# A change to a kernel

A Trainium2 kernel in raw Bass for eight cores. Each change is traced through the code before it is run; then its result is given, and at the end why.

## The inputs

From the reference program:

~~~python
kernel_name = 'mk_decoder_preln_d1_seqx_r4_e43b97'
~~~

The reference program's inputs, by name, type and shape, before any split over the cores:

~~~text
x: float32 [16, 112, 512]
ctx_2048: float32 [16, 375, 512]
mask_BxS2_ik0: int32 [16, 375]
L0_attn_Wq: float32 [512, 512]
L0_attn_Wk: float32 [512, 512]
L0_attn_Wv: float32 [512, 512]
L0_attn_Wo: float32 [512, 512]
L0_attn_Wdown: float32 [32, 32]
L0_attn_Wup: float32 [32, 32]
L0_xattn_Wq: float32 [512, 512]
L0_xattn_bq: float32 [512]
L0_xattn_Wk: float32 [512, 512]
L0_xattn_bk: float32 [512]
L0_xattn_Wv: float32 [512, 512]
L0_xattn_bv: float32 [512]
L0_xattn_Wo: float32 [512, 512]
L0_xattn_bo: float32 [512]
L0_xattn_ln_gamma: float32 [512]
L0_xattn_ln_beta: float32 [512]
L0_xattn_residual_scale: float32 []
L0_ffn_W1: float32 [2048, 512]
L0_ffn_W2: float32 [512, 2048]
L0_ffn_W3: float32 [2048, 512]
~~~

## The kernel

This version passes the check below. Parts that the changes do not touch are left out, as marked.

~~~python
import math
from contextlib import ExitStack
import concourse.bass as bass
from concourse import mybir
F32 = mybir.dt.float32
F32R = mybir.dt.float32r
I32 = mybir.dt.int32
ALU = mybir.AluOpType
ACT = mybir.ActivationFunctionType
AX_X = mybir.AxisListType.X
CORES = 8
B, T, D = 16, 112, 512
NB = B // CORES
S = 375
H, DH = 16, 32
F = 2048
P = 128
KC = D // P
HQ = P // DH
PT = NB * T
QT = HQ * T
KT = 3
KP = S // KT
SE = S + 1
EPS = 1e-5
SCALE = float(DH) ** -0.5
CLIP = 50.0
TOP, BOTTOM = math.exp(CLIP), math.exp(-CLIP)
HC = 256
CHUNKS = F // HC
FT = F // P
HSCALE = float(F) ** -0.5
W2T = 4
PIECES = FT // W2T
UNITS = NB * HQ
TILES = NB * KT
TS = 5
ITEMS = [(j, c) for j, chunks in ((0, range(TS)), (1, range(TS - 1)), (0, range(TS, CHUNKS)), (1, range(TS - 1, CHUNKS))) for c in chunks]
LEVELS = [(width, j, n) for block in range(2) for j in range(NB)
          for width, n in ((2, 2 * block), (2, 2 * block + 1), (4, block)) + ((8, 0),) * block]
QUADS = (0, 2, 1, 3)
SLOT = {"wk": 7, "wv": 1, "ctx0": 2, "xk": 3, "ctx1": 4, "wo": 6, "xv": 5, "xo": 0, "f0": 1, "f1": 3, "f2": 6, "f3": 2, "f4": 7, "f5": 4,
        "f6": 5, "f7": 0, "g0": 1, "g1": 3, "g2": 6, "g3": 2}
SPLITS = list(SLOT)
SLOTS = 8
FREE = {"xq": (("k_ready", 2),), "xo": (("q_ready", 2),), "f0": (("v_ready", 2),), "f1": (("ck_ready", 8),), "f2": (("y1_ready", 2),),
        "f3": (("cv_ready", 3),), "f4": (("cq_ready", 2),), "f5": (("cv_ready", 6),), "f6": (("cv_ready", 6),),
        "f7": (("y2_ready", 2),), "g0": (("rows_ready", TS + 1),), "g1": (("rows_ready", TS + 2),),
        "g2": (("rows_ready", TS + 3),), "g3": (("rows_ready", TS + 4),)}
LATE_HI = {2: (("f5", 0),), 3: (("f5", 1),), 4: (("f6", 0),), 5: (("f6", 1),), 6: (("f7", 0), ("f7", 1)), 7: (("g0", 0),), 8: (("g0", 1),),
           9: (("g1", 0), ("g1", 1)), 10: (("g2", 0),), 11: (("g2", 1),), 12: (("g3", 0),), 13: (("g3", 1),)}
LATE_LO = {2: (("f5", 0),), 3: (("f5", 1),), 4: (("f6", 0),), 5: (("f6", 1),), 6: (("f7", 0), ("f7", 1)), 7: (("g0", 0),), 8: (("g0", 1),),
           9: (("g1", 0),), 11: (("g1", 1), ("g2", 0)), 12: (("g2", 1),)}
ROW_PARTS = ("wo",)
WARM = (15, 1, 3)
def split_count(name, half):
    return 2 * SPLITS.index(name) + half + 1
def level_count(width, j, n):
    return 2 * LEVELS.index((width, j, n)) + 2
def f32(ap):
    return ap.bitcast(F32)
def three_pass(pe, out, w, m, start, stop, **kind):
    pe.matmul(out, w[0], m[0], start=start, stop=False, **kind)
    pe.matmul(out, w[0], m[1], start=False, stop=False, **kind)
    return pe.matmul(out, w[1], m[0], start=False, stop=stop, **kind)
def both(pair, *index):
    return [part[index] for part in pair]
SEMS = ("zeroed padded ones_done consts_done ident_in diag_in had_in small_in wide_in bo_in "
        "stats_done aggr_done veps_done rstd_done xn_done xt_ready x32_done wq_hi wq_lo xt_hi_done xt_lo_done "
        "folds_ready folds_done split_hi split_lo "
        "k_ready ks_done q_ready qraw_done qf_ready qs_done v_ready v_done "
        "ck_ready ck_done cv_ready cv_done "
        "sc_ready mx_done sub_done exp_done sum_done rtotal_done norm_done pt_ready pt_done av_ready oraw_done "
        "of_ready ot_hi_done ot_lo_done y1_ready x1_done "
        "cq_ready q2_done cs_ready clip_done cexp_done cav_ready "
        "rz_done on_done bo_done cot_hi cot_lo y2_ready ystats_done yaggr_done ysc_step yg_done xb_done x2_done "
        "mask_step rs_step gamma_done rows_ready rsilu_done rhf_done turned ht_done hd_ready odd_done near_step "
        "fly_step hid_hi_done hid_lo_done y3_ready out_ready out_done").split()
def build(nc, dram):
    with ExitStack() as scope:
        home = {}
        cursor = [nc.sbuf_base]
        def sb(name, shape, dt=F32):
            home[name] = -(-cursor[0] // 32) * 32
            cursor[0] = home[name] + 4 * math.prod(shape[1:])
            return nc.alloc_sbuf_tensor_at(name, shape, dt, offset=home[name])
        def over(name, first, at, shape, dt=F32):
            return nc.alloc_sbuf_tensor_at(name, shape, dt, offset=home[first] + 4 * at)
        def sem(name):
            return scope.enter_context(nc.semaphore(name))
        s = {n: sem(n) for n in SEMS}
        x_in = [sem(f"x_in_{j}") for j in range(NB)]
        arrived = {(n, h): sem(f"in_{n}_{h}") for n in SPLITS + ["xq"] for h in range(2)}
        wq_in = [sem(f"in_wq_{c}") for c in range(KC)]
        slots = [[sb(f"slot{n}_{part}", [P, KC * D], F32R) for part in ("hi", "lo")] for n in range(SLOTS)]
        raw = [over(f"raw{n}", f"slot{n}_lo", 0, [P, KC * D]) for n in range(SLOTS)]
        xq = raw[7][:].rearrange("p (c d) -> p c d", c=KC)
        x = sb("x", [T, NB, D])
        xn = sb("xn", [T, NB, D])
        xt = [sb(f"xt_{part}", [P, KC, PT], F32R) for part in ("hi", "lo")]
        ident = sb("ident", [P, P])
        had = sb("had", [P, P])
        fold_q, fold_v = sb("fold_q", [P, P]), sb("fold_v", [P, P])
        gamma, beta = sb("gamma", [T, D]), sb("beta", [T, D])
        bv = sb("bv", [KP, D])
        ones = sb("ones", [KP, T])
        eps, minus_half = sb("eps", [P, NB]), sb("minus_half", [P, NB])
        bq, bk = sb("bq", [P, KC]), sb("bk", [P, KC])
        mask, maskf, bound = sb("mask", [KP, TILES], I32), sb("maskf", [KP, TILES]), sb("bound", [KP, TILES])
        rs, rs2 = sb("rs", [P, 1]), sb("rs2", [P, 1])
        st, mv = sb("st", [T, NB, 6]), sb("mv", [T, NB, 2])
        veps, rstd = sb("veps", [T, NB]), sb("rstd", [T, NB])
        yst, ymv, ysc = sb("yst", [T, NB, 6]), sb("ymv", [T, NB, 2]), sb("ysc", [T, NB, 2])
        mx = sb("mx", [T, 2, KC])
        total, rtotal = sb("total", [T, 2, KC]), sb("rtotal", [T, 2, KC])
        fence, fence_act = sb("fence", [1, 1]), sb("fence_act", [1, 1])
        stage = sb("stage", [P, 13888])
        k2 = stage[:, 0:NB * KC * SE].rearrange("p (j c s) -> p j c s", j=NB, c=KC)
        v2 = stage[0:KP, 3008:3008 + TILES * D].rearrange("p (j k d) -> p j k d", j=NB, k=KT)
        x32 = stage[:, 6080:6080 + KC * PT].rearrange("p (c n) -> p c n", c=KC)
        q2 = stage[:, 6976:6976 + KC * PT].rearrange("p (c n) -> p c n", c=KC)
        oraw = stage[:, 6976:6976 + NB * QT].rearrange("p (j n) -> p j n", j=NB)
        ks, qs, qraw = (stage[:, at:at + KC * PT].rearrange("p (c n) -> p c n", c=KC) for at in (7872, 8768, 9664))
        e = stage[0:T, 9664:9664 + 4 * QT].rearrange("t (b c q) -> t b c q", b=4, c=KC)
        e2 = stage[0:KP, 7872:7872 + 2 * HQ * QT].rearrange("p (b h n) -> p b h n", b=2, h=HQ)
        pt = stage[0:T, 11456:11456 + 2 * QT].rearrange("t (b n) -> t b n", b=2)
        down_bd, up_bd = stage[:, 11456:11456 + P], stage[:, 11456 + P:11456 + 2 * P]
        v = stage[0:T, 12352:12352 + NB * D].rearrange("t (j d) -> t j d", j=NB)
        rz = stage[:, 12352:12352 + 2 * PT].rearrange("p (b h t) -> p b h t", b=2, h=2)
        on = stage[:, 12800:12800 + 2 * PT].rearrange("p (b h t) -> p b h t", b=2, h=2)
        bo = stage[0:T, 13376:13376 + D]
        fly = [stage[:, n * FT * PT:(n + 1) * FT * PT].rearrange("p (f t) -> p f t", f=FT) for n in range(2)]
        hid = [over("hid_hi", "stage", 2 * FT * PT, [P, FT, PT], F32R), over("hid_lo", "stage", FT * PT, [P, FT, PT], F32R)]
        rows_h = stage[0:T, 10752:10752 + 2 * HC].rearrange("t (i n) -> t i n", n=HC)
        gs = stage[0:T, 11264:11264 + 2 * HC].rearrange("t (b n) -> t b n", b=2)
        ht = stage[:, 11776:11776 + 2 * PT].rearrange("p (b n) -> p b n", b=2)
        bank = [scope.enter_context(nc.psum_tensor(f"bank{n}", [P, 512], F32)) for n in range(8)]
        def out_bank(j, pair):
            return bank[4 + 2 * j + pair]
        def weight(name):
            return [part[:].rearrange("p (c d) -> p c d", c=KC) for part in slots[SLOT[name]]]
        def context(n):
            return [part[:, 0:KC * SE].rearrange("p (c s) -> p c s", c=KC) for part in slots[SLOT[f"ctx{n}"]]]
        def chunk(c):
            return [part[:].rearrange("p (two c d) -> p c two d", two=2, c=KC) for part in slots[SLOT[f"f{c}"]]]
        def halves(name, half):
            src = raw[SLOT[name]]
            if name[:3] == "ctx":
                r = slice(2 * half, 2 * half + 2)
                return [a[:, 0:KC * SE].rearrange("p (c s) -> p c s", c=KC)[:, r, 0:S] for a in [src] + slots[SLOT[name]]]
            r = slice(half * KC * D // 2, (half + 1) * KC * D // 2)
            return [a[:, r] for a in [src] + slots[SLOT[name]]]
        block = scope.enter_context(nc.Block())
        @block.sync
        def _(sp):
            def load(name, parts=range(2)):
                for sem_name, value in FREE.get(name, ()):
                    sp.wait_ge(s[sem_name], value)
                for half in parts:
                    if name in ROW_PARTS:
                        src = dram[name].rearrange("(h r) (m n) -> r h m n", h=HQ, m=KC)
                        dst = raw[SLOT[name]][:].rearrange("p (h n) -> p h n", h=HQ)
                        two = slice(2 * half, 2 * half + 2)
                        for mt in range(KC):
                            sp.dma_start(dst[DH * mt:DH * (mt + 1), two], src[:, two, mt]).then_inc(arrived[name, half], 16)
                    elif name[:3] == "ctx":
                        src = dram[name].rearrange("p (c s) -> p c s", c=KC)[:, 2 * half:2 * half + 2]
                        sp.dma_start(halves(name, half)[0], src).then_inc(arrived[name, half], 16)
                    else:
                        n = KC * D // 2
                        dst = raw[7 if name == "xq" else SLOT[name]][:, half * n:(half + 1) * n]
                        sp.dma_start(dst, dram[name][:, half * n:(half + 1) * n]).then_inc(arrived[name, half], 16)
            for j in range(NB):
                sp.dma_start(x[:, j], dram["x"][:, j]).then_inc(x_in[j], 16)
            for c in range(KC):
                if c:
                    sp.wait_ge(x_in[c // 2], 16)
                sp.dma_start(raw[0][:, c * D:(c + 1) * D], dram["wq"][:, c * D:(c + 1) * D]).then_inc(wq_in[c], 16)
            turns = [(name, half) for name in ("wk", "wv", "ctx0", "xk") for half in range(2)]
            landed = wq_in + [arrived[turn] for turn in turns]
            for n, (name, half) in enumerate(turns):
                sp.wait_ge(landed[n], 16)
                load(name, (half,))
            for dst, name in ((bq[:], "bq"), (bk[:], "bk"), (mask[:], "mask")):
                sp.dma_start(dst, dram[name]).then_inc(s["small_in"], 16)
            sp.dma_start(rs[:], dram["rs"].to_broadcast([P, 1])).then_inc(s["small_in"], 16)
            load("ctx1")
            load("wo")
            load("xv")
            sp.dma_start(bv[:], dram["bv"].to_broadcast([KP, D])).then_inc(s["wide_in"], 16)
            load("xq")
            load("xo")
            sp.dma_start(bo, dram["bo"].to_broadcast([T, D])).then_inc(s["bo_in"], 16)
            sp.dma_start(had[:], dram["had"]).then_inc(s["had_in"], 16)
            sp.dma_start(gamma[:], dram["gamma"].to_broadcast([T, D])).then_inc(s["wide_in"], 16)
            sp.dma_start(beta[:], dram["beta"].to_broadcast([T, D])).then_inc(s["wide_in"], 16)
            for name in SPLITS[SPLITS.index("f0"):]:
                load(name)
            for n, (j, d) in enumerate(((0, slice(0, D)), (1, slice(0, HC)), (1, slice(HC, D)))):
                sp.wait_ge(s["out_ready"], n + 1)
                sp.dma_start(dram["out"][j][:, d], x[:, j, d]).then_inc(s["out_done"], 16)
            sp.wait_ge(s["out_done"], 16 * 3)
        @block.gpsimd
        def _(pool):
            inverted = [0]
            def inverse_deviation(r, j):
                inverted[0] += 1
                pool.wait_ge(s["aggr_done"], NB * r + j + 1)
                pool.tensor_tensor(veps[:, j:j + 1], mv[:, j, 1:2], eps[0:T, j:j + 1], ALU.add).then_inc(s["veps_done"], 1)
                pool.wait_ge(s["veps_done"], inverted[0])
                pool.tensor_tensor(rstd[:, j:j + 1], veps[:, j:j + 1], minus_half[0:T, j:j + 1], ALU.pow).then_inc(s["rstd_done"], 1)
            def normalise(u):
                pool.wait_ge(s["rtotal_done"], u + 1)
                pool.tensor_tensor(e[:, u % 4], e[:, u % 4], rtotal[:, u % 2].unsqueeze(2).to_broadcast([T, KC, T]),
                                   ALU.mult).then_inc(s["norm_done"], 1)
            def delta_scale(j):
                pool.wait_ge(s["yaggr_done"], j + 1)
                pool.tensor_scalar(ysc[:, j, 0:1], ymv[:, j, 1:2], rs2[0:T], EPS, ALU.mult, ALU.add).then_inc(s["ysc_step"], 1)
                pool.wait_ge(s["ysc_step"], 2 * j + 1)
                pool.tensor_tensor(ysc[:, j, 1:2], ysc[:, j, 0:1], minus_half[0:T, 0:1], ALU.pow).then_inc(s["ysc_step"], 1)
            def add_beta(j):
                pool.tensor_tensor(x[:, j], x[:, j], beta[:], ALU.add).then_inc(s["xb_done"], 1)
            pool.memset(ones[:], 1.0).then_inc(s["ones_done"], 1)
            pool.memset(down_bd, 0.0).then_inc(s["zeroed"], 1)
            pool.memset(up_bd, 0.0).then_inc(s["zeroed"], 1)
            pool.memset(eps[:], EPS).then_inc(s["consts_done"], 1)
            pool.memset(minus_half[:], -0.5).then_inc(s["consts_done"], 1)
            for n in range(NB):
                for part in context(n):
                    pool.memset(f32(part[:, :, S:SE]), 0.0).then_inc(s["padded"], 1)
            pool.wait_ge(s["consts_done"], 2)
            for j in range(NB):
                inverse_deviation(0, j)
            for u in range(UNITS):
                normalise(u)
            pool.wait_ge(s["wide_in"], 48)
            pool.wait_ge(s["rs_step"], 2)
            pool.tensor_scalar(gamma[:], gamma[:], rs[0:T], None, ALU.mult).then_inc(s["gamma_done"], 1)
            for j in range(NB):
                inverse_deviation(1, j)
            for j in range(NB):
                pool.wait_ge(s["xn_done"], NB + j + 1)
                add_beta(j)
            for j in range(NB):
                delta_scale(j)
                inverse_deviation(2, j)
        @block.tensor
        def _(pe):
            def split_ready(name, half=None):
                pe.wait_ge(s["split_lo"], split_count(name, 1 if half is None else half))
            def multiply_ones(times):
                for _ in range(times):
                    pe.matmul(bank[4][0:T, 0:T], ones[:], ones[:], start=True, stop=True)
            def transpose_x(r, j, out):
                pe.wait_ge(s["xn_done"], NB * r + j + 1)
                for c in range(KC):
                    last = pe.transpose(out[:, c * T:(c + 1) * T], xn[:, j, c * P:(c + 1) * P], ident[0:T, 0:T])
                last.then_inc(s["xt_ready"], 1)
            def project(name, mts, out, ready):
                w = [part[:].rearrange("p (c d) -> p c d", c=KC) for part in slots[0 if name == "wq" else SLOT[name]]]
                for c in range(KC):
                    if name == "wq":
                        pe.wait_ge(s["wq_lo"], c + 1)
                    elif mts[0] == 0 and c % 2 == 0:
                        split_ready(name, c // 2)
                    for low in range(2):
                        if name == "wq" and c == 0:
                            pe.wait_ge(s["xt_lo_done" if low else "xt_hi_done"], NB)
                        for o, mt in enumerate(mts):
                            at, m = out[o // 2][:, o % 2 * PT:(o % 2 + 1) * PT], slice(mt * P, (mt + 1) * P)
                            first, done = c == 0 and low == 0 and o % 2 == 0, c == KC - 1 and low == 1
                            last = pe.matmul(at, w[0][:, c, m], xt[low][:, c], start=first, stop=done, skip_group_check=True)
                            if not low:
                                pe.matmul(at, w[1][:, c, m], xt[0][:, c], start=False, stop=False, skip_group_check=True)
                            if done and o % 2:
                                last.then_inc(s[ready], 1)
            def cross_query(j, out):
                for half in range(2):
                    pe.wait_ge(arrived["xq", half], 16)
                for mt in range(KC):
                    for c in range(KC):
                        last = pe.matmul(out[:, mt * T:(mt + 1) * T], xq[:, c, mt * P:(mt + 1) * P], x32[:, c, j * T:(j + 1) * T],
                                         start=c == 0, stop=c == KC - 1)
                last.then_inc(s["cq_ready"], 1)
            def rows(name, j, out):
                w = weight(name)
                for c in range(KC):
                    last = three_pass(pe, out, both(xt, slice(None), c, slice(j * T, (j + 1) * T)), both(w, slice(None), c), c == 0, c == KC - 1)
                return last
            def context_keys(n, mt):
                w, ctx, out = weight("xk"), context(n), bank[4 + mt % 2]
                for c in range(KC):
                    last = three_pass(pe, out[:, 0:SE], both(w, slice(None), c, slice(mt * P, (mt + 1) * P)),
                                      both(ctx, slice(None), c), c == 0, c == KC - 1)
                last.then_inc(s["ck_ready"], 1)
            def context_values(n, kt, out):
                w, ctx = weight("xv"), context(n)
                for c in range(KC):
                    last = three_pass(pe, out[0:KP, :], both(ctx, slice(None), c, slice(kt * KP, (kt + 1) * KP)),
                                      both(w, slice(None), c), c == 0, c == KC - 1)
                last.then_inc(s["cv_ready"], 1)
            def scores(us):
                for u in us:
                    if u >= 4:
                        pe.wait_ge(s["pt_done"], u - 3)
                for mt in range(KC):
                    for u in us:
                        j, h = u // HQ, u % HQ
                        r, tokens = slice(DH * h, DH * (h + 1)), slice(j * T, (j + 1) * T)
                        last = pe.matmul(bank[h][0:T, mt * T:(mt + 1) * T], qs[r, mt, tokens], ks[r, mt, tokens], start=True, stop=True)
                        if mt == KC - 1:
                            last.then_inc(s["sc_ready"], 1)
            def transpose_p(u):
                pe.wait_ge(s["norm_done"], u + 1)
                for mt in range(KC):
                    last = pe.transpose(bank[u % HQ][0:T, mt * T:(mt + 1) * T], e[:, u % 4, mt], ident[0:T, 0:T])
                last.then_inc(s["pt_ready"], 1)
            def attend(u):
                j, h = u // HQ, u % HQ
                pe.wait_ge(s["pt_done"], u + 1)
                for mt in range(KC):
                    head = mt * HQ + h
                    last = pe.matmul(bank[6 + j][DH * mt:DH * (mt + 1), h * T:(h + 1) * T], v[:, j, head * DH:(head + 1) * DH],
                                     pt[:, u % 2, mt * T:(mt + 1) * T], start=True, stop=True)
                last.then_inc(s["av_ready"], 1)
            def fold_outputs(j):
                pe.wait_ge(s["oraw_done"], j + 1)
                pe.matmul(bank[6 + j][:, 0:QT], fold_v[:], oraw[:, j], start=True, stop=True).then_inc(s["of_ready"], 1)
            def self_output(j, out):
                split_ready("wo")
                pe.wait_ge(s["ot_lo_done"], j + 1)
                rows("wo", j, out[0:T, :]).then_inc(s["y1_ready"], 1)
            def cross_scores(n):
                j, kt = n // KT, n % KT
                for mt in range(KC):
                    for h in range(HQ):
                        if mt == 0 and n:
                            pe.wait_ge(s["cexp_done"], HQ * (n - 1) + h + 1)
                        r = slice(DH * h, DH * (h + 1))
                        last = pe.matmul(bank[h][0:KP, mt * T:(mt + 1) * T], k2[r, j, mt, kt * KP:(kt + 1) * KP],
                                         q2[r, mt, j * T:(j + 1) * T], start=True, stop=True)
                        if mt == KC - 1:
                            last.then_inc(s["cs_ready"], 1)
            def cross_attend(n):
                j, kt = n // KT, n % KT
                first, done = kt == 0, kt == KT - 1
                for h in range(HQ):
                    pe.wait_ge(s["clip_done"], HQ * n + h + 1)
                    pe.matmul(out_bank(j, 0)[DH * h:DH * (h + 1), 0:QT], ones[:, 0:DH], e2[:, n % 2, h], start=first, stop=done)
                for mt in range(KC):
                    for h in range(HQ):
                        head = mt * HQ + h
                        last = pe.matmul(out_bank(j, 1)[DH * h:DH * (h + 1), mt * T:(mt + 1) * T], v2[:, j, kt, head * DH:(head + 1) * DH],
                                         e2[:, n % 2, h, mt * T:(mt + 1) * T], start=first and mt == 0, stop=done, skip_group_check=True)
                last.then_inc(s["cav_ready"], 1)
            def cross_output(j, cs=range(KC)):
                w, out = weight("xo"), out_bank(j, 0)[0:T, :]
                if cs[0] == 0:
                    split_ready("xo")
                    pe.wait_ge(s["bo_done"], j + 1)
                    pe.matmul(out[:, QT:D], ones[0:1, :], bo[0:1, QT:D], start=False, stop=False, skip_group_check=True)
                for c in cs:
                    pe.wait_ge(s["cot_lo"], 2 * j + c // 2 + 1)
                    last = three_pass(pe, out, both(xt, slice(None), c, slice(j * T, (j + 1) * T)), both(w, slice(None), c),
                                      False, c == KC - 1, skip_group_check=True)
                if cs[-1] == KC - 1:
                    last.then_inc(s["y2_ready"], 1)
            def up_rows(p, kcs):
                j, c = ITEMS[p]
                if p >= 4:
                    pe.wait_ge(s["rhf_done"], p - 3)
                split_ready(f"f{c}")
                for kc in kcs:
                    last = three_pass(pe, bank[p % 4][0:T, :].rearrange("t (two d) -> t two d", two=2),
                                      both(xt, slice(None), kc, slice(j * T, (j + 1) * T)), both(chunk(c), slice(None), kc), kc == 0, kc == KC - 1)
                if kcs[-1] == KC - 1:
                    last.then_inc(s["rows_ready"], 1)
            def turn(p):
                pe.wait_ge(s["rhf_done"], p + 1)
                if p >= 2:
                    pe.wait_ge(s["near_step"], 2 * (p - 1))
                for t in range(2):
                    last = pe.transpose(bank[4 + p % 2][:, t * T:(t + 1) * T], rows_h[:, p % 2, t * P:(t + 1) * P], ident[0:T, 0:T])
                last.then_inc(s["turned"], 1)
            def hadamard(p):
                pe.wait_ge(s["ht_done"], p + 1)
                pe.matmul(bank[4 + p % 2][:, PT:2 * PT], had[:], ht[:, p % 2], start=True, stop=True).then_inc(s["hd_ready"], 1)
            def down(j, quad, out, parts=range(4), d=slice(0, D), alone=False):
                pe.wait_ge(s["hid_lo_done"], KC * j + QUADS.index(quad) + 1)
                for f in (4 * quad + part for part in parts):
                    group, t = f // 8, f % 8
                    name = f"g{t // 2}"
                    split_ready(name, group)
                    at = group * 2 * D + t % 2 * D
                    last = three_pass(pe, out[0:T, d], both(hid, slice(None), f, slice(j * T, (j + 1) * T)),
                                      [part[:, at + d.start:at + d.stop] for part in slots[SLOT[name]]], f == 0 or alone and f % 4 == 0, f == FT - 1,
                                      skip_group_check=True)
                if quad == QUADS[-1]:
                    last.then_inc(s["y3_ready"], 1)
            pe.wait_ge(s["ones_done"], 1)
            multiply_ones(WARM[0])
            pe.wait_ge(s["ident_in"], 16)
            for j in range(NB):
                transpose_x(0, j, bank[6 + j])
                multiply_ones(WARM[1 + j])
            project("wq", (0, 1, 2, 3), (bank[2], bank[3]), "q_ready")
            pe.wait_ge(s["diag_in"], 16 * 2 * HQ)
            pe.matmul(bank[5][:, 0:P], down_bd, down_bd, start=True, stop=True)
            pe.matmul(bank[5][:, P:2 * P], down_bd, up_bd, start=True, stop=True).then_inc(s["folds_ready"], 1)
            project("wk", (0, 1), (bank[0],), "k_ready")
            pe.wait_ge(s["folds_done"], 2)
            for half in range(2):
                pe.wait_ge(s["qraw_done"], half + 1)
                pe.matmul(bank[6 + half][:, 0:2 * PT], fold_q[:], qraw[:, 2 * half:2 * half + 2].rearrange("p c n -> p (c n)"),
                          start=True, stop=True).then_inc(s["qf_ready"], 1)
            project("wk", (2, 3), (bank[1],), "k_ready")
            split_ready("wv")
            rows("wv", 0, bank[4][0:T, :]).then_inc(s["v_ready"], 1)
            pe.wait_ge(s["ks_done"], 2)
            pe.wait_ge(s["qs_done"], 2)
            scores(range(HQ))
            rows("wv", 1, bank[5][0:T, :]).then_inc(s["v_ready"], 1)
            pe.wait_ge(s["padded"], 2 * NB)
            split_ready("xk")
            pe.wait_ge(s["v_done"], 1)
            context_keys(0, 0)
            pe.wait_ge(s["v_done"], 2)
            context_keys(0, 1)
            for u in range(UNITS):
                transpose_p(u)
                if u == 2:
                    split_ready("ctx1")
                if u == 6:
                    split_ready("xv")
                if u < 6:
                    pe.wait_ge(s["ck_done"], u + 1)
                    context_keys((u + 2) // KC, (u + 2) % KC)
                else:
                    pe.wait_ge(*((s["ck_done"], 8) if u == 6 else (s["x1_done"], 1)))
                    context_values(0, u - 6, bank[5 - u % 2])
                attend(u)
                if u in (1, 3):
                    scores((u + 3, u + 4))
                if u == 4:
                    fold_outputs(0)
                if u == 5:
                    pe.wait_ge(s["ck_done"], 7)
                    self_output(0, bank[4])
            transpose_x(1, 0, bank[6])
            pe.wait_ge(s["cv_done"], 1)
            context_values(0, 2, bank[5])
            fold_outputs(1)
            pe.wait_ge(s["cv_done"], 2)
            pe.wait_ge(s["x32_done"], 1)
            cross_query(0, bank[4])
# ... lines 456 to 483 left out
            cross_attend(5)
            pe.wait_ge(s["cexp_done"], HQ * TILES)
            pe.wait_ge(s["xt_lo_done"], 3)
            pe.wait_ge(s["had_in"], 16)
            for p in range(len(ITEMS)):
                if p == TS - 1:
# ... lines 490 to 510 left out
            for quad in QUADS[:-1]:
                down(1, quad, bank[7])
            down(1, QUADS[-1], bank[7], d=slice(0, HC))
            down(1, QUADS[-1], bank[4], d=slice(HC, D), alone=True)
        @block.scalar
        def _(act):
            def split_hi(name, half):
                src, hi, _ = halves(name, half)
                act.wait_ge(arrived[name, half], 16 * KC if name in ROW_PARTS else 16)
                act.activation(hi, src, ACT.Copy).then_inc(s["split_hi"], 1)
            def own_x_hi(j):
                act.wait_ge(s["xt_ready"], j + 1)
                act.activation(xt[0][:, :, j * T:(j + 1) * T], bank[6 + j][:, 0:QT].rearrange("p (c t) -> p c t", c=KC),
                               ACT.Copy).then_inc(s["xt_hi_done"], 1)
            def query_weight_hi(c):
                act.wait_ge(wq_in[c], 16)
                act.activation(slots[0][0][:, c * D:(c + 1) * D], raw[0][:, c * D:(c + 1) * D], ACT.Copy).then_inc(s["wq_hi"], 1)
            def raw_queries(half):
                act.wait_ge(s["q_ready"], half + 1)
                act.activation(qraw[:, 2 * half:2 * half + 2].rearrange("p c n -> p (c n)"), bank[2 + half][:, 0:2 * PT],
                               ACT.Copy).then_inc(s["qraw_done"], 1)
            def own_keys(half):
                act.wait_ge(s["k_ready"], half + 1)
                act.activation(ks[:, 2 * half:2 * half + 2].rearrange("p c n -> p (c n)"), bank[half][:, 0:2 * PT],
                               ACT.Copy).then_inc(s["ks_done"], 1)
            def own_queries(half):
                act.wait_ge(s["qf_ready"], half + 1)
                act.activation(qs[:, 2 * half:2 * half + 2].rearrange("p c n -> p (c n)"), bank[6 + half][:, 0:2 * PT],
                               ACT.Copy).then_inc(s["qs_done"], 1)
            def own_values(j):
                act.wait_ge(s["v_ready"], j + 1)
                act.activation(v[:, j], bank[4 + j][0:T, :], ACT.Copy).then_inc(s["v_done"], 1)
            def context_keys(i):
                n, mt = i // KC, i % KC
                act.wait_ge(s["ck_ready"], i + 1)
                act.activation(k2[:, n, mt], bank[4 + mt % 2][:, 0:SE], ACT.Identity, bias=bk[:, mt:mt + 1]).then_inc(s["ck_done"], 1)
            def exp(u):
                act.wait_ge(s["sub_done"], u + 1)
                act.activation(e[:, u % 4], e[:, u % 4], ACT.Exp, scale=SCALE).then_inc(s["exp_done"], 1)
            def pt_copy(u):
                act.wait_ge(s["pt_ready"], u + 1)
                if u >= 2:
                    act.wait_ge(s["av_ready"], u - 1)
                act.activation(pt[:, u % 2], bank[u % HQ][0:T, 0:QT], ACT.Copy).then_inc(s["pt_done"], 1)
            def outputs_raw(j):
                act.wait_ge(s["av_ready"], HQ * j + HQ)
                act.activation(oraw[:, j], bank[6 + j][:, 0:QT], ACT.Copy).then_inc(s["oraw_done"], 1)
            def outputs_hi(j):
                act.wait_ge(s["of_ready"], j + 1)
                act.activation(xt[0][:, :, j * T:(j + 1) * T], bank[6 + j][:, 0:QT].rearrange("p (c t) -> p c t", c=KC),
                               ACT.Copy).then_inc(s["ot_hi_done"], 1)
            def rows_turned(j):
                act.wait_ge(s["xt_ready"], NB + j + 1)
                act.activation(x32[:, :, j * T:(j + 1) * T], bank[6][:, 0:QT].rearrange("p (c t) -> p c t", c=KC),
                               ACT.Copy).then_inc(s["x32_done"], 1)
            def cross_query(j, src):
                act.wait_ge(s["cq_ready"], j + 1)
                for mt in range(KC):
                    last = act.activation(q2[:, mt, j * T:(j + 1) * T], src[:, mt * T:(mt + 1) * T], ACT.Identity, bias=bq[:, mt:mt + 1])
                last.then_inc(s["q2_done"], 1)
            def cross_exp(n):
                if n >= 2:
                    act.wait_ge(s["cav_ready"], n - 1)
                for h in range(HQ):
                    act.wait_ge(s["cs_ready"], HQ * n + h + 1)
                    act.activation(e2[:, n % 2, h], bank[h][0:KP, 0:QT], ACT.Exp, scale=SCALE).then_inc(s["cexp_done"], 1)
            def cross_out_hi(j, p):
                act.wait_ge(s["on_done"], 2 * j + p + 1)
                act.activation(xt[0][:, 2 * p:2 * p + 2, j * T:(j + 1) * T], on[:, p], ACT.Copy).then_inc(s["cot_hi"], 1)
            def output_bias(j):
                if j == 0:
                    act.wait_ge(s["bo_in"], 16)
                act.wait_ge(s["rz_done"], 2 * j + 2)
                act.activation(out_bank(j, 0)[0:T, 0:QT], bo[:, 0:QT], ACT.Copy).then_inc(s["bo_done"], 1)
            def x_hi(j):
                act.wait_ge(s["xt_ready"], 2 * NB + j + 1)
                act.activation(xt[0][:, :, j * T:(j + 1) * T], out_bank(j, 1)[:, 0:QT].rearrange("p (c t) -> p c t", c=KC),
                               ACT.Copy).then_inc(s["xt_hi_done"], 1)
            def rows_gate(p):
                act.wait_ge(s["rows_ready"], p + 1)
                if p >= 2:
                    act.wait_ge(s["rhf_done"], p - 1)
                act.activation(gs[:, p % 2], bank[p % 4][0:T, 0:HC], ACT.Silu).then_inc(s["rsilu_done"], 1)
            def turned(p):
                act.wait_ge(s["turned"], p + 1)
                if p >= 2:
                    act.wait_ge(s["hd_ready"], p - 1)
                act.activation(ht[:, p % 2], bank[4 + p % 2][:, 0:PT], ACT.Copy).then_inc(s["ht_done"], 1)
            def odd(p):
                j, c = ITEMS[p]
                act.wait_ge(s["hd_ready"], p + 1)
                act.activation(fly[1][:, 2 * c + 1, j * T:(j + 1) * T], bank[4 + p % 2][:, PT + T:2 * PT], ACT.Copy).then_inc(s["odd_done"], 1)
            def hidden_hi(j, parts=range(4)):
                act.wait_ge(s["fly_step"], level_count(8, j, 0))
                for quad in (QUADS[i] for i in parts):
                    part = slice(4 * quad, 4 * quad + 4), slice(j * T, (j + 1) * T)
                    act.activation(hid[0][:, part[0], part[1]], fly[1][:, part[0], part[1]], ACT.Copy).then_inc(s["hid_hi_done"], 1)
            act.dma_start(ident[:], dram["ident"]).then_inc(s["ident_in"], 16)
            act.wait_ge(s["zeroed"], 2)
            for g in range(HQ):
                r = slice(DH * g, DH * g + DH)
                act.dma_start(down_bd[r, r], dram["wdown_t"]).then_inc(s["diag_in"], 16)
                act.dma_start(up_bd[r, r], dram["wup"]).then_inc(s["diag_in"], 16)
            own_x_hi(0)
            query_weight_hi(0)
            own_x_hi(1)
            query_weight_hi(1)
            query_weight_hi(2)
            query_weight_hi(3)
            split_hi("wk", 0)
            split_hi("wk", 1)
            raw_queries(0)
            raw_queries(1)
            split_hi("wv", 0)
            own_keys(0)
            own_queries(0)
            own_queries(1)
            split_hi("wv", 1)
            own_keys(1)
            split_hi("ctx0", 0)
            split_hi("ctx0", 1)
            own_values(0)
            split_hi("xk", 0)
            split_hi("xk", 1)
            own_values(1)
            exp(0)
            exp(1)
            split_hi("ctx1", 0)
            act.wait_ge(s["small_in"], 64)
            context_keys(0)
            exp(2)
            split_hi("ctx1", 1)
            context_keys(1)
            for u in range(UNITS):
                if u == 4:
                    outputs_raw(0)
                if u == 5:
                    outputs_hi(0)
                if u == 6:
                    split_hi("xo", 0)
                    split_hi("xo", 1)
                pt_copy(u)
                if u == 0:
                    exp(3)
                if u in (0, 1):
                    split_hi("wo", u)
                if u in (2, 4):
                    exp(u + 2)
                if u in (3, 5):
                    split_hi("xv", u // 2 - 1)
                if u + 2 < UNITS:
# ... lines 662 to 687 left out
            x_hi(0)
            act.activation(fence_act[:], ones[0:1, 0:1], ACT.Silu)
            split_hi("f4", 0)
            cross_out_hi(1, 0)
# ... lines 692 to 716 left out
        def _(dve):
            def split_lo(name, half):
                src, hi, lo = halves(name, half)
                dve.wait_ge(s["split_hi"], split_count(name, half))
                dve.tensor_tensor(lo, src, f32(hi), ALU.subtract).then_inc(s["split_lo"], 1)
            def statistics(r, j):
                n = NB * r + j
                dve.bn_stats(st[:, j], x[:, j]).then_inc(s["stats_done"], 1)
                dve.wait_ge(s["stats_done"], n + 1)
                dve.memset(fence[:], 0.0)
                dve.bn_aggr(mv[:, j], st[:, j]).then_inc(s["aggr_done"], 1)
            def apply(r, j):
                dve.wait_ge(s["rstd_done"], NB * r + j + 1)
                dve.tensor_scalar(xn[:, j], x[:, j], mv[:, j, 0:1], rstd[:, j:j + 1], ALU.subtract, ALU.mult).then_inc(s["xn_done"], 1)
            def own_x_lo(j):
                dve.wait_ge(s["xt_hi_done"], j + 1)
                dve.tensor_tensor(xt[1][:, :, j * T:(j + 1) * T], bank[6 + j][:, 0:QT].rearrange("p (c t) -> p c t", c=KC),
                                  f32(xt[0][:, :, j * T:(j + 1) * T]), ALU.subtract).then_inc(s["xt_lo_done"], 1)
            def query_weight_lo(c):
                dve.wait_ge(s["wq_hi"], c + 1)
                dve.tensor_tensor(slots[0][1][:, c * D:(c + 1) * D], raw[0][:, c * D:(c + 1) * D], f32(slots[0][0][:, c * D:(c + 1) * D]),
                                  ALU.subtract).then_inc(s["wq_lo"], 1)
            def x_lo(j):
                dve.wait_ge(s["xt_hi_done"], NB + j + 1)
                dve.tensor_tensor(xt[1][:, :, j * T:(j + 1) * T], out_bank(j, 1)[:, 0:QT].rearrange("p (c t) -> p c t", c=KC),
                                  f32(xt[0][:, :, j * T:(j + 1) * T]), ALU.subtract).then_inc(s["xt_lo_done"], 1)
            def context_values(i, src):
                dve.wait_ge(s["cv_ready"], i + 1)
                dve.tensor_tensor(v2[:, i // KT, i % KT], src[0:KP, :], bv[:], ALU.add).then_inc(s["cv_done"], 1)
            def from_maximum(u):
                scores = bank[u % HQ][0:T, 0:QT].rearrange("t (c k) -> t c k", c=KC)
                dve.wait_ge(s["sc_ready"], u + 1)
                dve.reduce_max(mx[:, u % 2], scores, AX_X).then_inc(s["mx_done"], 1)
                dve.wait_ge(s["mx_done"], u + 1)
                if u >= 4:
                    dve.wait_ge(s["pt_ready"], u - 3)
                dve.tensor_tensor(e[:, u % 4], scores, mx[:, u % 2].unsqueeze(2).to_broadcast([T, KC, T]), ALU.subtract).then_inc(s["sub_done"], 1)
            def invert_total(u):
                dve.wait_ge(s["exp_done"], u + 1)
                dve.reduce_sum(total[:, u % 2], e[:, u % 4], AX_X).then_inc(s["sum_done"], 1)
                dve.wait_ge(s["sum_done"], u + 1)
                if u >= 2:
                    dve.wait_ge(s["norm_done"], u - 1)
                dve.reciprocal(rtotal[:, u % 2], total[:, u % 2]).then_inc(s["rtotal_done"], 1)
            def outputs_lo(j):
                dve.wait_ge(s["ot_hi_done"], j + 1)
                dve.tensor_tensor(xt[1][:, :, j * T:(j + 1) * T], bank[6 + j][:, 0:QT].rearrange("p (c t) -> p c t", c=KC),
                                  f32(xt[0][:, :, j * T:(j + 1) * T]), ALU.subtract).then_inc(s["ot_lo_done"], 1)
            def add_self(j, src):
                dve.wait_ge(s["y1_ready"], j + 1)
                dve.tensor_tensor(x[:, j], src[0:T, :], x[:, j], ALU.add).then_inc(s["x1_done"], 1)
                dve.wait_ge(s["x1_done"], j + 1)
            def clip(n, hs=range(HQ)):
                for h in hs:
                    dve.wait_ge(s["cexp_done"], HQ * n + h + 1)
                    dve.tensor_scalar(e2[:, n % 2, h], e2[:, n % 2, h], bound[:, n:n + 1], BOTTOM,
                                      ALU.min, ALU.max).then_inc(s["clip_done"], 1)
            def cross_out(j, p):
                dve.wait_ge(s["cav_ready"], KT * (j + 1))
                total, values = (out_bank(j, i)[:, 2 * p * T:2 * (p + 1) * T].rearrange("p (h t) -> p h t", h=2) for i in range(2))
                dve.reciprocal(rz[:, p], total).then_inc(s["rz_done"], 1)
                dve.wait_ge(s["rz_done"], 2 * j + p + 1)
                dve.tensor_tensor(on[:, p], values, rz[:, p], ALU.mult).then_inc(s["on_done"], 1)
            def cross_out_lo(j, p):
                dve.wait_ge(s["cot_hi"], 2 * j + p + 1)
                part = slice(2 * p, 2 * p + 2), slice(j * T, (j + 1) * T)
                dve.tensor_tensor(xt[1][:, part[0], part[1]], on[:, p], f32(xt[0][:, part[0], part[1]]), ALU.subtract).then_inc(s["cot_lo"], 1)
            def delta_statistics(j):
                dve.wait_ge(s["y2_ready"], j + 1)
                dve.bn_stats(yst[:, j], out_bank(j, 0)[0:T, :]).then_inc(s["ystats_done"], 1)
                dve.wait_ge(s["ystats_done"], j + 1)
                dve.memset(fence[:], 0.0)
                dve.bn_aggr(ymv[:, j], yst[:, j]).then_inc(s["yaggr_done"], 1)
            def delta_gamma(j):
                dve.wait_ge(s["yaggr_done"], j + 1)
                dve.wait_ge(s["xt_ready"], NB + j + 1)
                dve.wait_ge(s["gamma_done"], 1)
                dve.memset(fence[:], 0.0)
                dve.scalar_tensor_tensor(out=xn[:, j], in0=out_bank(j, 0)[0:T, :], scalar=ymv[:, j, 0:1], in1=gamma[:],
                                         op0=ALU.subtract, op1=ALU.mult).then_inc(s["yg_done"], 1)
            def add_delta(j):
                dve.wait_ge(s["ysc_step"], 2 * j + 2)
                dve.wait_ge(s["yg_done"], j + 1)
                dve.wait_ge(s["xb_done"], j + 1)
                dve.memset(fence[:], 0.0)
                dve.scalar_tensor_tensor(out=x[:, j], in0=xn[:, j], scalar=ysc[:, j, 1:2], in1=x[:, j],
                                         op0=ALU.mult, op1=ALU.add).then_inc(s["x2_done"], 1)
                dve.wait_ge(s["x2_done"], j + 1)
            def rows_hidden(p):
                dve.wait_ge(s["rsilu_done"], p + 1)
                if p >= 2:
                    dve.wait_ge(s["turned"], p - 1)
                dve.scalar_tensor_tensor(out=rows_h[:, p % 2], in0=bank[p % 4][0:T, HC:2 * HC], scalar=HSCALE, in1=gs[:, p % 2],
                                         op0=ALU.mult, op1=ALU.mult).then_inc(s["rhf_done"], 1)
            def near(p):
                j, c = ITEMS[p]
                a, b = bank[4 + p % 2][:, PT:PT + T], fly[1][:, 2 * c + 1, j * T:(j + 1) * T]
                dve.wait_ge(s["odd_done"], p + 1)
                dve.tensor_tensor(fly[0][:, 2 * c, j * T:(j + 1) * T], a, b, ALU.add).then_inc(s["near_step"], 1)
                dve.tensor_tensor(fly[0][:, 2 * c + 1, j * T:(j + 1) * T], a, b, ALU.subtract).then_inc(s["near_step"], 1)
            def level(width, j, n):
                before = LEVELS.index((width, j, n))
                f = slice(2 * width * n, 2 * width * (n + 1))
                src, dst = (fly[i][:, f, j * T:(j + 1) * T].rearrange("p (two s) t -> p two s t", two=2) for i in ((0, 1) if width != 4 else (1, 0)))
                if width == 2:
                    dve.wait_ge(s["near_step"], 2 * ITEMS.index((j, 2 * n + 1)) + 2)
                if before:
                    dve.wait_ge(s["fly_step"], 2 * before)
                dve.tensor_tensor(dst[:, 0], src[:, 0], src[:, 1], ALU.add).then_inc(s["fly_step"], 1)
                dve.tensor_tensor(dst[:, 1], src[:, 0], src[:, 1], ALU.subtract).then_inc(s["fly_step"], 1)
            def flies(p):
                near(p)
                j, c = ITEMS[p]
                if c % 2:
                    level(2, j, c // 2)
                if c % 4 == 3:
                    level(4, j, c // 4)
            def hidden_lo(j, parts=range(4)):
                for i in parts:
                    quad = QUADS[i]
                    part = slice(4 * quad, 4 * quad + 4), slice(j * T, (j + 1) * T)
                    dve.wait_ge(s["hid_hi_done"], KC * j + i + 1)
                    dve.tensor_tensor(hid[1][:, part[0], part[1]], fly[1][:, part[0], part[1]], f32(hid[0][:, part[0], part[1]]),
                                      ALU.subtract).then_inc(s["hid_lo_done"], 1)
            def add_ffn(j, src, count, d):
                dve.wait_ge(s["y3_ready"], count)
                dve.tensor_tensor(x[:, j, d], src[0:T, d], x[:, j, d], ALU.add).then_inc(s["out_ready"], 1)
# ... lines 844 to 887 left out
            split_lo("xv", 1)
            dve.wait_ge(s["small_in"], 64)
            dve.tensor_copy(maskf[:], mask[:]).then_inc(s["mask_step"], 1)
            dve.wait_ge(s["mask_step"], 1)
# ... lines 892 to 897 left out
            dve.wait_ge(s["mask_step"], 3)
            dve.wait_ge(s["wide_in"], 48)
            add_self(0, bank[4])
            statistics(1, 0)
# ... lines 902 to 935 left out
            apply(2, 0)
            clip(5, range(2, HQ))
            x_lo(0)
            split_lo("f3", 1)
# ... lines 940 to 970 left out
            hidden_lo(1)
            add_ffn(0, bank[6], 1, slice(0, D))
            add_ffn(1, bank[7], 2, slice(0, D))
            dve.wait_ge(s["out_ready"], 2)
            add_ffn(1, bank[4], 3, slice(HC, D))
def layouts(i):
    import numpy as np
    def stationary(w):
        return w.T.reshape(KC, P, D).transpose(1, 0, 2).reshape(P, KC * D)
    def column(v):
        return v.reshape(KC, P).T
    def hidden(w):
        return w.T.reshape(KC, P, CHUNKS, HC).transpose(2, 1, 0, 3).reshape(CHUNKS, P, KC * HC)
    h = np.ones((1, 1), np.float32)
    while h.shape[0] < P:
        h = np.block([[h, h], [h, -h]])
    w1, w3 = hidden(i["L0_ffn_W1"]), hidden(i["L0_ffn_W3"])
    w2 = i["L0_ffn_W2"].T.reshape(2, PIECES, W2T // 2, P, D).transpose(1, 3, 0, 2, 4).reshape(PIECES, P, W2T * D)
    shared = {
        "wq": stationary(i["L0_attn_Wq"]), "wk": stationary(i["L0_attn_Wk"]), "wv": stationary(i["L0_attn_Wv"]),
        "wo": stationary(i["L0_attn_Wo"]), "wdown_t": i["L0_attn_Wdown"].T, "wup": i["L0_attn_Wup"],
        "xq": stationary(i["L0_xattn_Wq"]), "xk": stationary(i["L0_xattn_Wk"]), "xv": stationary(i["L0_xattn_Wv"]),
        "xo": stationary(i["L0_xattn_Wo"]), "bq": column(i["L0_xattn_bq"]), "bk": column(i["L0_xattn_bk"]),
# ... lines 994 to 1002 left out
    for core in range(CORES):
        r = slice(core * NB, (core + 1) * NB)
        own = {"x": i["x"][r].transpose(1, 0, 2), "mask": i["mask_BxS2_ik0"][r].reshape(NB, KT, KP).transpose(2, 0, 1).reshape(KP, NB * KT)}
        for n in range(NB):
# ... lines 1007 to 1009 left out
def kernel(**inputs):
    import numpy as np
    import concourse.bacc as bacc
    from concourse.bass_utils import run_bass_kernel_spmd
    nc = bacc.Bacc("TRN2", target_bir_lowering=False, num_devices=1)
    cores = layouts({n: np.asarray(a) for n, a in inputs.items()})
    dram = {n[3:]: nc.dram_tensor(n, a.shape, mybir.dt.from_np(a.dtype), kind="ExternalInput").ap() for n, a in cores[0].items()}
    dram["out"] = nc.dram_tensor("out", (NB, T, D), F32, kind="ExternalOutput").ap()
    build(nc, dram)
    r = run_bass_kernel_spmd(nc, cores, core_ids=list(range(CORES)))
    return np.concatenate([r.results[c]["out"] for c in range(CORES)], axis=0)
~~~

## The check

Each version is built for the chip and then run in the instruction-level simulator with its race detector on. The run must end, and the outputs must be finite and agree with the reference within bounds. A version can fail by a data race, a semaphore race, a deadlock, NaN or inf, wrong values, a read of memory that it has not written, or a refusal by the build. The simulator fills memory that was never written with NaN and refuses most reads of bytes that still belong to an earlier tile.

## Change 1, to the kernel above

~~~diff
--- before.py
+++ after.py
@@ -65,7 +65,7 @@
     return pe.matmul(out, w[1], m[0], start=False, stop=stop, **kind)
 def both(pair, *index):
     return [part[index] for part in pair]
-SEMS = ("zeroed padded ones_done consts_done ident_in diag_in had_in small_in wide_in bo_in "
+SEMS = ("zeroed padded ones_done consts_done ident_in diag_in blocks_done had_in small_in wide_in bo_in "
         "stats_done aggr_done veps_done rstd_done xn_done xt_ready x32_done wq_hi wq_lo xt_hi_done xt_lo_done "
         "folds_ready folds_done split_hi split_lo "
         "k_ready ks_done q_ready qraw_done qf_ready qs_done v_ready v_done "
@@ -113,6 +113,7 @@
         yst, ymv, ysc = sb("yst", [T, NB, 6]), sb("ymv", [T, NB, 2]), sb("ysc", [T, NB, 2])
         mx = sb("mx", [T, 2, KC])
         total, rtotal = sb("total", [T, 2, KC]), sb("rtotal", [T, 2, KC])
+        blocks = sb("blocks", [P, 2, DH])
         fence, fence_act = sb("fence", [1, 1]), sb("fence_act", [1, 1])
         stage = sb("stage", [P, 13888])
         k2 = stage[:, 0:NB * KC * SE].rearrange("p (j c s) -> p j c s", j=NB, c=KC)
@@ -231,6 +232,12 @@
             pool.wait_ge(s["consts_done"], 2)
             for j in range(NB):
                 inverse_deviation(0, j)
+            pool.wait_ge(s["diag_in"], 32)
+            pool.wait_ge(s["zeroed"], 2)
+            for g in range(HQ):
+                r = slice(DH * g, DH * g + DH)
+                for n, dst in enumerate((down_bd, up_bd)):
+                    pool.tensor_copy(dst[r, r], blocks[r, n]).then_inc(s["blocks_done"], 1)
             for u in range(UNITS):
                 normalise(u)
             pool.wait_ge(s["wide_in"], 48)
@@ -404,7 +411,7 @@
                 transpose_x(0, j, bank[6 + j])
                 multiply_ones(WARM[1 + j])
             project("wq", (0, 1, 2, 3), (bank[2], bank[3]), "q_ready")
-            pe.wait_ge(s["diag_in"], 16 * 2 * HQ)
+            pe.wait_ge(s["blocks_done"], 2 * HQ)
             pe.matmul(bank[5][:, 0:P], down_bd, down_bd, start=True, stop=True)
             pe.matmul(bank[5][:, P:2 * P], down_bd, up_bd, start=True, stop=True).then_inc(s["folds_ready"], 1)
             project("wk", (0, 1), (bank[0],), "k_ready")
@@ -606,11 +613,10 @@
                     part = slice(4 * quad, 4 * quad + 4), slice(j * T, (j + 1) * T)
                     act.activation(hid[0][:, part[0], part[1]], fly[1][:, part[0], part[1]], ACT.Copy).then_inc(s["hid_hi_done"], 1)
             act.dma_start(ident[:], dram["ident"]).then_inc(s["ident_in"], 16)
-            act.wait_ge(s["zeroed"], 2)
-            for g in range(HQ):
-                r = slice(DH * g, DH * g + DH)
-                act.dma_start(down_bd[r, r], dram["wdown_t"]).then_inc(s["diag_in"], 16)
-                act.dma_start(up_bd[r, r], dram["wup"]).then_inc(s["diag_in"], 16)
+            for n, name in enumerate(("wdown_t", "wup")):
+                act.dma_start(blocks[:, n].rearrange("(g r) c -> g r c", g=HQ), dram[name].unsqueeze(0).to_broadcast([HQ, DH, DH])).then_inc(s["diag_in"], 16)
+            act.wait_ge(s["ones_done"], 1)
+            act.activation(fence_act[:], ones[0:1, 0:1], ACT.Exp)
             own_x_hi(0)
             query_weight_hi(0)
             own_x_hi(1)
~~~

### Trace

1. Hunks in order.
 - `SEMS`: adds `blocks_done`.
 - `blocks = sb("blocks", [P, 2, DH])`: 256 bytes a partition, placed before `fence`, `fence_act` and `stage`, which move up.
 - GpSimd: after both `inverse_deviation(0, j)` calls it waits on `diag_in` 32 and `zeroed` 2, then makes eight 32×32 copies from `blocks` into `down_bd`/`up_bd`, each adding 1 to `blocks_done`.
 - PE: waits for `blocks_done` 8 instead of `diag_in` 128.
 - ACT queue: eight DMAs into the diagonal blocks and the `zeroed` wait go. Two DMAs into `blocks`, an `ones_done` wait and an `ACT.Exp` into `fence_act` come.

2. `blocks_done`: is the name created and is there a free semaphore? `s = {n: sem(n) for n in SEMS}` makes it. `arrived` holds (20 + 1) × 2 = 42, `wq_in` 4, `x_in` 2, and `SEMS` about a hundred. The sum is near 150, below the 256 on the core, of which some are reserved.

3. Space, in bytes per partition.
 - Slots: 16 × 8192 = 131072. `x`, `xn`: 8192, to 139264. `xt`: 2 × 3584, to 146432. `ident`, `had`, two folds: 2048, to 148480. `gamma`, `beta`: 4096, to 152576. `bv`: 2048, to 154624. `ones`: 448, to 155072.
 - Small tensors padded to 32, from `eps` through `ysc`: 64 + 64 + 96 + 64 + 64 + 32 + 64 + 128 = 576, to 155648. `mx`, `total`, `rtotal`: 96, to 155744. `blocks`: 256, to 156000. Two fences: 64, to 156064. `stage`: 13888 × 4 = 55552, to 211616.
 - The usable space is about 208 KiB, so about 1,200 bytes remain, against about 1,450 before. The exact value of `nc.sbuf_base` is not shown, so this fits if the base takes only the carveout.
 - The overlays `hid` and `raw` use `home`, which moves with the allocation.

4. Semaphore counts. Each of two DMAs adds 16 to `diag_in`: 32 is the full total, so no partial completion can meet it. GpSimd increments: g = 0 gives 1 and 2, g = 1 gives 3 and 4, g = 3 gives 7 and 8. PE waits for `2 * HQ` = 8, also the full total.

5. Can the new GpSimd wait form a cycle? GpSimd first does `inverse_deviation(0, 0)` and `(0, 1)`, which need `aggr_done` from DVE and hence `x_in`. PE needs their `rstd` through `xn_done` before `project("wq", ...)`, and reaches the `blocks_done` wait only afterwards. The two ACT-queue DMAs wait for nothing. `normalise(0)` comes later on GpSimd and needs scores that come after the folds, so the chain runs one way.

6. Are the GpSimd copies ordered after the zero fills? `pool.wait_ge(s["zeroed"], 2)` stands ahead of them. That matters because consecutive Pool instructions are not a barrier between cores, and this wait supplies completion. The destinations `dst[r, r]` are disjoint diagonal blocks, fp32 in SBUF, starting at partitions 0, 32, 64 and 96: legal for GpSimd.

7. Later reuse: `down_bd` shares `stage` column 11456 with `pt`. `pt_copy(0)` waits on `pt_ready`, from PE after the fold matmuls in PE's order, and those matmuls wait for all eight copies. No early overwrite appears.

8. ACT neighbours. The new Exp reads `ones[0:1, 0:1]` after `act.wait_ge(s["ones_done"], 1)`, and `ones` is filled by the first GpSimd memset. It writes `fence_act`, written again only by the printed Silu, long after ACT has waited on `qf_ready`, which follows ACT's own later `qraw_done` increments. The removed `zeroed` wait protected only the removed diagonal DMAs. Closed.

9. The two DMAs themselves. Source: `dram[name].unsqueeze(0).to_broadcast([HQ, DH, DH])`, shape [4, 32, 32], a leading step of 0. A repeating source is allowed. The shape of `wdown_t` is the transposed 32×32 weight in `layouts`, which is partly left out.
 Destination: `blocks[:, n].rearrange("(g r) c -> g r c", g=HQ)`. A row of `blocks` is 64 elements, so the pattern is [2048, 4], [64, 32], [1, 32] with offset 32·n. Dim 0 steps 32 partitions; dim 1, which is not leading, steps one whole partition.
 Does an SBUF-side DMA honour a partition step in dim 1? The Trainium skill's DMA page, "Rules for kernel authors", says that such a pattern builds and runs but mis-addresses: the partition comes from dim 0 only, and later steps are applied inside that partition's row. The exemption there is for a destination walked through a DGE shape register, which this code does not ask for. The source has step 0 on g and 32 on r, so its two outer dims cannot be flattened into one of 128. So nothing printed turns it into a plain 128-partition pattern.

10. Run by hand under that rule, n = 0. For g = 0, r = 0 the 32 values land in partition 0 at element 0. For r = 1 they land in partition 0 at element 64, past the 64-element row of `blocks`. For r = 31 they are at element 1984, 7936 bytes on, inside `stage`. g = 1 does the same in partition 32, g = 3 in partition 96. Partitions 1–31, 33–63, 65–95 and 97–127 of `blocks` receive nothing.
 The stray bytes fall in `fence`, `fence_act` and the low columns of `stage`, an area for `k2`, written later.

11. First reader: GpSimd, g = 0, `pool.tensor_copy(dst[r, r], blocks[r, n])` reads partitions 0–31. Partition 0 holds data; partitions 1–31 were never written under any name, since only these two DMAs write `blocks`. The completion count still reaches 32, so nothing holds the read back. That is a read of unwritten memory filled with NaN. If it were let through, the NaN would reach `fold_q` and `fold_v` by the matmuls in bank 5.

12. Had the pattern been taken flat (partition × row + element), partition 32g + r would receive row r for each g, all 128 partitions would be filled, and every other step closes. Whether the simulator addresses the pattern as the chip does is not shown by the code, and that is the main uncertainty. A refusal by a builder check is a smaller possibility.

13. Weighing: the counts, order, space and Exp prefetch close. The one open place is the partition-splitting destination. By the addressing rule it leaves 124 of 128 partitions of `blocks` unwritten on every schedule, and the first GpSimd copy meets them. The forecast is a read of never-written memory, with a pass if the simulator takes the pattern flat.

Verdict before the run: it reads memory that it has not written, or goes out of bounds (chance of passing: 42 in 100).

### Result

The version was refused by the build.

~~~text
AssertionError: Cannot rearrange SBTensorHandle or PSumTensorHandle across different partitions
  line 1024, in kernel: build(nc, dram)
  line 522, in build: @block.scalar
  line 617, in _: act.dma_start(blocks[:, n].rearrange("(g r) c -> g r c", g=HQ), dram[name].unsqueeze(0).to_broadcast([HQ, DH, DH])).then_inc(s["diag_in"], 16)
~~~

## Trying a fix

Step 9 found it: at line 617, `"(g r) c -> g r c"` splits the 128 partitions of `blocks[:, n]`, which the build refuses "across different partitions". The repair needs an unsplit destination; repeating the weights in `layouts` supplies a matching [128, 32] source and keeps two DMAs.

~~~diff
--- before.py
+++ after.py
@@ -615,5 +615,5 @@
             act.dma_start(ident[:], dram["ident"]).then_inc(s["ident_in"], 16)
             for n, name in enumerate(("wdown_t", "wup")):
-                act.dma_start(blocks[:, n].rearrange("(g r) c -> g r c", g=HQ), dram[name].unsqueeze(0).to_broadcast([HQ, DH, DH])).then_inc(s["diag_in"], 16)
+                act.dma_start(blocks[:, n], dram[name]).then_inc(s["diag_in"], 16)
             act.wait_ge(s["ones_done"], 1)
             act.activation(fence_act[:], ones[0:1, 0:1], ACT.Exp)
@@ -995,5 +995,5 @@
     shared = {
         "wq": stationary(i["L0_attn_Wq"]), "wk": stationary(i["L0_attn_Wk"]), "wv": stationary(i["L0_attn_Wv"]),
-        "wo": stationary(i["L0_attn_Wo"]), "wdown_t": i["L0_attn_Wdown"].T, "wup": i["L0_attn_Wup"],
+        "wo": stationary(i["L0_attn_Wo"]), "wdown_t": np.tile(i["L0_attn_Wdown"].T, (HQ, 1)), "wup": np.tile(i["L0_attn_Wup"], (HQ, 1)),
         "xq": stationary(i["L0_xattn_Wq"]), "xk": stationary(i["L0_xattn_Wk"]), "xv": stationary(i["L0_xattn_Wv"]),
         "xo": stationary(i["L0_xattn_Wo"]), "bq": column(i["L0_xattn_bq"]), "bk": column(i["L0_xattn_bk"]),
~~~

Both sides of each DMA are now [128, 32], with row 32g + r holding weight row r, so every partition of `blocks` is filled. Two DMAs still make 32 on `diag_in`, and eight copies make 8 on `blocks_done`. Remaining risks are the 256 bytes of `blocks`, whose base is not printed, an unseen use of the small weights in the left-out part of `layouts`, and a hidden ordering fault. These look small. Chance of passing: 87 in 100.

The patched version failed with a data race.

~~~text
RaceCondition: Serialization hazard (Pool instruction with Q7 core 2 reading SBUF partitions 32-47 then Pool instruction with Q7 core 0 reading SBUF partitions 32-47): the earlier instruction is Pool instruction #18 and engine Pool is only synchronized with Pool instructions through #17 when the current instruction issues; two Q7 cores both reading, or both writing, the same 16 SBUF partitions at the same time can corrupt data and hang the Pool engine (seen on trn2 hardware). Make the Pool engine wait for the earlier instruction's completion before it issues the current one.
Earlier instruction:
I-227 :  PL TensorTensor wait:S[veps_done]>=2 out=[dt.float32@rstd_97_set+1:[[2, 112], [1, 1]]] in=[dt.float32@veps_96_set+1:[[2, 112], [1, 1]], dt.float32@minus_half_86_set+1:[[2, 112], [1, 1]]] op=AluOpType.pow  update:S[rstd_done]++1
Current instruction:
[cut]
~~~

### A second try, on top of the first

The first try cured the build refusal; a race that it hid now shows. The earlier instruction, Pool #18, is the `pow` of `inverse_deviation(0, 1)`. It starts at partition 0, so core 2 reads partitions 32-47. The description of the current instruction is cut, but core 0 on those partitions fits the first copy with g = 1: `blocks[r, n]` starts at partition 32, and cores are counted from there. Pool's `veps_done` wait at 2 covers only the instruction before the `pow`; the waits on `diag_in` and `zeroed` say nothing of it. The added copy loop set this off. The repair must make Pool wait for `rstd_done` 2 before the copies. Copies of different g use disjoint partitions, and copies of one g use the same cores, so one wait before the loop serves all.

~~~diff
--- before.py
+++ after.py
@@ -233,4 +233,5 @@
             for j in range(NB):
                 inverse_deviation(0, j)
+            pool.wait_ge(s["rstd_done"], NB)
             pool.wait_ge(s["diag_in"], 32)
             pool.wait_ge(s["zeroed"], 2)
~~~

Both `pow` instructions have completed when `rstd_done` reaches 2, and its later increments come after this wait in Pool's order, so no deadlock or semaphore race arises. `normalise(0)` switches back to cores counted from partition 0, but its `rtotal_done` wait follows the scores, which follow the PE's wait for all eight copies. The remaining risk is an ordering in left-out lines that leaned on the removed ACT wait, or wrong values. Chance of passing: 88 in 100.

The patched version passed the check.

The pass confirms that the unsplit destination and the `rstd_done` wait together cure both faults under the check. The patched version was not run on a chip. It gives up the `to_broadcast` source: `np.tile` in `layouts` now supplies four copies of each weight. Pool's wait at `veps_done` 2 does not cover "only the instruction before the `pow`": the message has Pool "synchronized with Pool instructions through #17", so the instructions before #17 are covered too.

## Why change 1 failed

The build's rule comes from the message: an SBUF or PSUM handle may not be rearranged across partitions. Before the change, each diagonal DMA took a plain slice, `down_bd[r, r]` or `up_bd[r, r]`.

The DMAs that the copies replaced ran on no Pool core.

On a chip. The build refuses this version, so no program exists and nothing reaches a chip.

The trace in hindsight. Step 9 reached the right expression and the right property, "dim 1, which is not leading, steps one whole partition", then took it as given that the pattern builds. Step 12 reduced a refusal to "a smaller possibility". Steps 10 and 11 therefore followed a program that never existed, and step 13 and the verdict named a fault at run time, or a pass, where the build had already stopped.

The printed code gave a sign. Every other printed SBUF rearrange keeps the partition letter whole, as in `"p (c d) -> p c d"` and `"p (h n) -> p h n"`. Where `load` must reach partition groups for `wo`, it loops over `mt` and slices `dst[DH * mt:DH * (mt + 1), two]`; only the DRAM side is written `"(h r) (m n) -> r h m n"`.

Step 6 ordered the copies after the zero fills and called their start partitions legal. It did not ask which cores the copies use, or whether the last `pow`, which step 5 had placed before them, was complete. So step 12's "every other step closes" and step 13's "The one open place" were false: a flat pattern would have met this race, not passed. The first try's forecast left room for "a hidden ordering fault" without looking for this one.

The unwritten partitions forecast in step 11 were never run, and the patched version lacks them, because its two plain DMAs fill all 128 partitions of `blocks`. In step 2 the semaphores recount to 137, not near 150, with 89 names in `SEMS`; its conclusion is unchanged. The byte total in step 3, 211616, holds.

To carry over. When an operand in raw Bass rearranges an SBUF or PSUM handle, check that its partition letter stays whole: a split such as `"(g r) c -> g r c"` is refused at build. When the operands of a Pool compute instruction start at another partition than those of an earlier one, check that a Pool wait or an explicit drain covers the completion of every earlier instruction in which a different core reads the same 16 partitions that this one reads, or writes the same 16 that it writes.
